# A change to a kernel

A Trainium2 kernel in raw Bass. Each change is traced through the code before it is run; then its result is given, and at the end why.

## The inputs

The reference program's inputs, by name, type and shape:

~~~text
r_user_rep: float32 [512, 512]
r_indices: int32 [512, 50]
L0_rec_item_embeddings: float32 [12500, 512]
L0_rec_W_fuse: float32 [1024, 512]
L0_rec_b_fuse: float32 [512]
L0_rec_W_proj: float32 [512, 12500]
L0_rec_b_proj: float32 [12500]
~~~

## The kernel

This version passes the check below. Parts that the changes do not touch are left out, as marked.

~~~python
from contextlib import ExitStack
import concourse.bass as bass
from concourse import mybir
P = 128
F32 = mybir.dt.float32
F32R = mybir.dt.float32r
I32 = mybir.dt.int32
ALU = mybir.AluOpType
ACT = mybir.ActivationFunctionType
AX_X = mybir.AxisListType.X
TILES = 4
HK = 4
CHUNK = 500
# ... lines 14 to 33 stand in the diff
def retrieval_scores(nc, user_t_in, indices, table, w_fuse, b_fuse, last_item, w_proj, b_proj, out):
    H, B = user_t_in.shape
    K = indices.shape[1] // TILES
    V = table.shape[0]
    CHUNKS = V // CHUNK
# ... lines 39 to 45 stand in the diff
    out_dram = out.rearrange("(t p) v -> t p v", p=P)
    out_pairs = out.rearrange("(q s p) v -> s p q v", q=2, s=2, p=P)
    with ExitStack() as ctx:
        def sb(name, shape, dt=F32):
            return ctx.enter_context(nc.sbuf_tensor(name, shape, dt))
        def sem(name):
            return ctx.enter_context(nc.semaphore(name))
        w_hi = sb("w_hi", [P, 2 * UNITS, 2, CHUNK], F32R)
# ... lines 54 to 64 left out
        out_sb = sb("out_sb", [P, OUT_SLOTS, CHUNK])
        key_left = sb("key_left", [P, 2, K])
        key_sorted = sb("key_sorted", [P, SORTED])
        mask = sb("mask", [P, TILES, SORTED])
        rows = sb("rows", [P, TILES, COLUMNS + 1], I32)
        lap_row = sb("lap_row", [P, TILES], I32)
        n_inner = sb("n_inner", [P, TILES])
        most = sb("most", [P, TILES])
        over = sb("over", [P, 2, TILES])
# ... lines 74 to 79 stand in the diff
            def fb(name, shape, dt=F32):
                return first.enter_context(nc.sbuf_tensor(name, shape, dt))
            w0_hi = fb("w0_hi", [P, HK, CHUNK], F32R)
            w0_lo = fb("w0_lo", [P, HK, CHUNK], F32R)
            ring = fb("ring", [P, RING, H])
# ... lines 85 to 87 left out
            wf_ret = fb("wf_ret", [P, HK, H])
            ret_t = fb("ret_t", [P, HK, P])
# ... lines 90 to 101 left out
        pair_out = [part_out[:, 0, :, :], part_out[:, 1, :, :], out_sb[:, 0:2, :]]
        pairs_ps = [ctx.enter_context(nc.psum_tensor(f"pair{i}", [P, 2, 512], F32)) for i in range(4)]
        banks = [pairs_ps[i // 2][:, i % 2, :] for i in range(8)]
        idx = out_sb[:, 0, 0:TILES * K].bitcast(I32)
        key = out_sb[:, 0, TILES * K:2 * TILES * K]
        flags = out_sb[:, 1, 0:TILES * K]
# ... lines 108 to 119 stand in the diff
        first_idx_landed = sem("first_idx_landed")
        idx_landed = sem("idx_landed")
        user_landed = [sem(f"user_landed{k}") for k in range(HK)]
# ... lines 123 to 130 left out
        bias_landed = [sem(f"bias_landed{s}") for s in range(BIAS_SLOTS)]
        out_stored = [sem(f"out_stored{s}") for s in range(OUT_SLOTS)]
        slot_landed = [sem(f"slot_landed{p}") for p in range(RING)]
# ... lines 134 to 139 stand in the diff
        ident_ready = sem("ident_ready")
        dve_step = sem("dve_step")
        rows_ready = sem("rows_ready")
        rest_ready = sem("rest_ready")
        counted = sem("counted")
        counts_moved = sem("counts_moved")
        laps_ready = sem("laps_ready")
        n_left_ready = sem("n_left_ready")
        mask_ready = sem("mask_ready")
        kept_ready = sem("kept_ready")
        added = sem("added")
        home_added = sem("home_added")
        last_added = sem("last_added")
        slot_summed = sem("slot_summed")
        user_fused = sem("user_fused")
        ret_turned = sem("ret_turned")
        ret_ready = sem("ret_ready")
        fused = sem("fused")
# ... lines 158 to 160 left out
        lo_ready = sem("lo_ready")
        projected = sem("projected")
        evacuated = sem("evacuated")
        first_evacuated = sem("first_evacuated")
# ... lines 165 to 181 left out
        sum_kept = sem("sum_kept")
        b_seeded = sem("b_seeded")
        c_seeded = sem("c_seeded")
# ... lines 185 to 193 stand in the diff
            return (w_hi, w_lo)[of][:, 2 * (c - 1) + k // 2, :, :]
        def chunk_rows(of, c, k):
            if c % RESIDENT == 0:
# ... lines 197 to 208 left out
            return {B11: b_block(i, 0, 0), B21: b_block(i, 1, 0), B22: b_block(i, 1, 1), T3: b_block(i, 0, 1),
                    T1: t_sums[:, 0, :, :], T2: t_sums[:, 1, :, :], T4: t_sums[:, 1, :, :]}[u]
        def units_made(i, u):
# ... lines 212 to 225 stand in the diff
            return wide_ps[(TURN_EVERY * t + c) % 3]
        def group_of(t, c):
            return TILES * c + t if c >= RESIDENT else RESIDENT * t + c
        def wait_evacuated(engine, g):
            if g < RESIDENT:
                engine.wait_ge(first_evacuated, g + 1)
# ... lines 232 to 234 left out
        @block.sync
        def _(sp):
# ... lines 237 to 243 stand in the diff
                sp.dma_start(bias[:, c % BIAS_SLOTS:c % BIAS_SLOTS + 1, 0:CHUNK],
                             bp_dram[:, c * CHUNK:(c + 1) * CHUNK].unsqueeze(1).to_broadcast([P, 1, CHUNK]))\
                  .then_inc(bias_landed[c % BIAS_SLOTS], 16)
            def store(t, c):
                g = group_of(t, c)
                wait_evacuated(sp, g)
                sp.dma_start(out_dram[t, :, c * CHUNK:(c + 1) * CHUNK], out_sb[:, g % OUT_SLOTS, :])\
                  .then_inc(out_stored[g % OUT_SLOTS], 16)
            sp.dma_start(idx[:, 0:K], indices[:, 0:K]).then_inc(first_idx_landed, 16)
            for k in range(HK):
                sp.dma_start(wf_user[:, k, :], wf_dram[0, :, k, :]).then_inc(wf_user_landed[k], 16)
                if k == 0:
                    sp.dma_start(idx[:, K:TILES * K], indices[:, K:TILES * K]).then_inc(idx_landed, 16)
            sp.dma_start(last_rows[:], last_item.to_broadcast([P, H])).then_inc(last_landed, 16)
            load_chunk(0)
            sp.wait_ge(total_zeroed, 1)
            for row in (0, LO_ROW):
                sp.dma_start(bias_rows[row:row + RESIDENT, :],
                             b_proj[0:RESIDENT * CHUNK].rearrange("(c n) -> c n", n=CHUNK))\
# ... lines 263 to 281 stand in the diff
            def load_pair(i):
                for j in range(2):
                    for k in range(2):
                        load_block(i, k, j)
            def load_pair_bias(i):
                for j in range(2):
                    c = pair_chunk(i, j)
                    sp.dma_start(pair_bias[i % 2][j].unsqueeze(1),
                                 bp_dram[:, c * CHUNK:(c + 1) * CHUNK].unsqueeze(1).to_broadcast([P, 1, CHUNK]))\
                      .then_inc(pair_bias_landed[i % 2][j], 16)
            def store_pair(i, n):
# ... lines 293 to 295 left out
                sp.wait_ge(pair_evacuated, e + 1)
                sp.dma_start(out_pairs[half, :, :, c * CHUNK:(c + 1) * CHUNK], pair_out[e % OUT_SLOTS])\
                  .then_inc(pair_stored[e % OUT_SLOTS], 16)
            for c in range(RESIDENT):
# ... lines 300 to 302 left out
                if c == 1:
                    sp.wait_ge(lo_ready, 2 * RESIDENT)
# ... lines 305 to 308 left out
            sp.wait_ge(f_ready, HK * TILES)
# ... lines 310 to 312 left out
            for c in range(RESIDENT):
                store(3, c)
                if c == 1:
                    sp.wait_ge(lo_ready, 2 * (RESIDENT + 1))
# ... lines 317 to 320 left out
                if c == 4:
                    sp.wait_ge(s_lo_ready, 2)
# ... lines 323 to 332 left out
            for i in range(ROUNDS):
                if i + 2 < ROUNDS:
                    sp.wait_ge(unit_lo, units_made(i, B22))
# ... lines 336 to 344 left out
            for q in range(2):
                sp.wait_ge(last_evacuated, q + 1)
                c = CHUNKS - 1
                sp.dma_start(out_dram[2 * q, :, c * CHUNK:(c + 1) * CHUNK], pair_out[(4 * ROUNDS - 1) % OUT_SLOTS][:, q, :])\
                  .then_inc(last_stored, 16)
            for s in range(OUT_SLOTS):
                sp.wait_ge(out_stored[s], 16 * len(range(s, TILES * (RESIDENT + 1), OUT_SLOTS)))
                sp.wait_ge(pair_stored[s], 16 * len(range(s, 4 * ROUNDS - 1, OUT_SLOTS)))
            sp.wait_ge(last_stored, 32)
        @block.gpsimd
        def _(pool):
# ... lines 356 to 361 stand in the diff
            def gather(to, column, **how):
                return nc.gpsimd.indirect_dma_start(
# ... lines 364 to 374 stand in the diff
                elif j > last_add(u):
                    pool.wait_ge(ret_turned, u + 1)
                else:
                    pool.wait_ge(added, adds_done(u, j))
            def gather_home(t):
                if t:
                    pool.wait_ge(home_added, t)
                gather(home[:], rows[:, t, 0:1]).then_inc(home_landed[t], 16)
            def more_laps(t):
# ... lines 384 to 409 stand in the diff
                act.dma_start(user_t[:, k, :], user_dram[k]).then_inc(user_landed[k], 16)
            def split_hi(c, halves=(0, 1)):
                for h in halves:
                    act.wait_ge(w_landed[raw_of(c)][h], 16 * raw_uses(c))
                    if c >= RESIDENT and h == 0:
                        act.wait_ge(projected, group_of(TILES - 1, c - RESIDENT) + 1)
                    nc.scalar.copy(chunk_unit(0, c, 2 * h), raws[raw_of(c)][:, 2 * h:2 * h + 2, :])\
                      .then_inc(hi_ready, 1)
            def keep(i):
                nc.scalar.activation(kept[i], ident[:], ACT.Copy, scale=mask[:, 0, DVE_FIRST + i + 1:DVE_FIRST + i + 2])\
                  .then_inc(kept_ready, 1)
            def mean(t):
                act.wait_ge(ret_turned, t + 1)
                if t:
                    act.wait_ge(fused, HK * t)
                for k in range(HK):
                    nc.scalar.mul(ret_t[:, k, :], turn_bank(t)[:, k * P:(k + 1) * P], 1.0 / K).then_inc(ret_ready, 1)
            def fused_hi(t, parts=range(HK)):
                for n in parts:
                    act.wait_ge(fused, HK * t + n + 1)
                    nc.scalar.activation(f_hi[:, t, n, :], fused_ps[n][:, t * P:(t + 1) * P], ACT.Identity,
                                         bias=bf_col[:, n:n + 1]).then_inc(f_hi_ready, 1)
            def keep_last(j):
                act.wait_ge(mask_ready, 2)
                act.wait_ge(fused, HK)
                nc.scalar.activation(ret_t[:, j, :], ident[:], ACT.Copy,
                                     scale=mask[:, 1, last_add(1) + j + 2:last_add(1) + j + 3]).then_inc(kept_ready, 1)
            def evacuate_first(c):
# ... lines 438 to 440 left out
                nc.scalar.copy(out_sb[:, c % OUT_SLOTS, :], group_bank(0, c)[:, 0:CHUNK]).then_inc(first_evacuated, 1)
            def store_first(c):
                act.wait_ge(first_evacuated, c + 1)
# ... lines 444 to 449 left out
            nc.scalar.copy(bias_pick, ident[:, 0:RESIDENT]).then_inc(bias_hi_ready, 1)
            act.wait_ge(bias_hi_ready, 1)
            nc.scalar.copy(bias_pick[LO_ROW:LO_ROW + RESIDENT, :],
                           ident[LO_ROW:LO_ROW + RESIDENT, LO_ROW:LO_ROW + RESIDENT]).then_inc(bias_hi_ready, 1)
# ... lines 454 to 457 left out
            split_hi(2, (0,))
            mean(0)
            split_hi(2, (1,))
            split_hi(3, (0,))
            act.wait_ge(bf_landed, 16)
            fused_hi(0)
            split_hi(3, (1,))
            for c in range(RESIDENT):
# ... lines 466 to 480 stand in the diff
            def s_hi_of(q):
                act.wait_ge(s_summed, q + 1)
                nc.scalar.copy(s_hi[:, q, :, :, :].rearrange("p a k n -> p (a k n)"),
                               s_sum[:, :, :].rearrange("p a n -> p (a n)")).then_inc(s_hi_ready, 1)
            def unit_hi_of(i, u):
                if u in (B11, B21):
                    act.wait_ge(pair_landed[pair_raw(i, 0)][u == B21], 16 * pair_loads(i))
                elif u == B22:
# ... lines 489 to 559 left out
        def _(dve):
            steps = [0]
            def then(instruction):
                steps[0] += 1
                instruction.then_inc(dve_step, 1)
                dve.wait_ge(dve_step, steps[0])
            def keys(a, b):
                here, raw = key[:, a:b], idx[:, a:b]
# ... lines 568 to 575 stand in the diff
                    if t == 0:
                        nc.vector.tensor_scalar(rows[:, t, 8 * n:8 * n + 8], top, -1.0, None, ALU.mult)\
                          .then_inc(rows_ready, 1)
                    rest = key_left[:, n % 2, :]
                    then(nc.vector.match_replace(out=rest, in_to_replace=top, in_values=src, imm_value=-float(LAST)))
                    src = rest
                if t:
                    nc.vector.tensor_scalar(rows[:, t, 0:SORTED], key_sorted[:], -1.0, None, ALU.mult)\
# ... lines 584 to 591 stand in the diff
                dve.wait_ge(rows_ready, SORTED // 8 + t)
# ... lines 593 to 616 stand in the diff
                if t == 0 and i == 0:
                    nc.vector.tensor_scalar(total_ps[:], here, mask[:, 0, 1:2], None, ALU.mult).then_inc(added, 1)
# ... lines 619 to 625 stand in the diff
                if i == last_add(t):
                    dve.wait_ge(ret_turned, t)
                nc.vector.scalar_tensor_tensor(total[:] if i == last_add(t) else total_ps[:], here,
                                               mask[:, t, i + 1:i + 2], total_ps[:], ALU.mult, ALU.add).then_inc(added, 1)
            def add_last(t):
                share = n_left[:, t:t + 1]
                if t == 0:
                    dve.wait_ge(added, adds_done(0, DVE_FIRST - 1))
                    nc.vector.scalar_tensor_tensor(total_ps[:], last_rows[:], share, total_ps[:], ALU.mult, ALU.add)\
# ... lines 635 to 638 left out
                else:
                    dve.wait_ge(added, adds_done(t - 1, last_add(t - 1)))
                nc.vector.tensor_scalar(total_ps[:], last_rows[:], share, None, ALU.mult).then_inc(last_added, 1)
# ... lines 642 to 655 stand in the diff
            def split_lo(c, halves=(0, 1)):
                for h in halves:
                    dve.wait_ge(hi_ready, 2 * c + h + 1)
                    raw, hi, lo = raws[raw_of(c)], chunk_unit(0, c, 2 * h), chunk_unit(1, c, 2 * h)
                    step = 1 if c < RESIDENT else 2
                    for k in range(0, 2, step):
                        m = nc.vector.tensor_tensor(lo[:, k:k + step, :], raw[:, 2 * h + k:2 * h + k + step, :],
                                                    hi[:, k:k + step, :].bitcast(F32), ALU.subtract)
                    m.then_inc(lo_ready, 1)
# ... lines 665 to 669 left out
            def fused_lo(t, parts=range(HK)):
                for n in parts:
                    dve.wait_ge(f_hi_ready, HK * t + n + 1)
                    nc.vector.scalar_tensor_tensor(f_lo[:, t, n, :], fused_ps[n][:, t * P:(t + 1) * P],
                                                   bf_col[:, n:n + 1], f_hi[:, t, n, :].bitcast(F32),
                                                   ALU.add, ALU.subtract).then_inc(f_ready, 1)
            def evacuate(t, c):
# ... lines 677 to 680 left out
                if c < RESIDENT:
                    ps, row = group_bank(t, c), bias[:, c, 0:CHUNK]
                    if t == 1:
                        dve.wait_ge(bias_landed[c], 16)
                else:
                    ps, row = single_ps[t], one_bias[:, 0:CHUNK]
                    if t == 0:
                        dve.wait_ge(one_bias_landed, 16)
                nc.vector.tensor_tensor(out_sb[:, g % OUT_SLOTS, :], ps[:, 0:CHUNK], row, ALU.add).then_inc(evacuated, 1)
# ... lines 690 to 692 left out
            def s_sums(q):
# ... lines 694 to 698 left out
                nc.vector.tensor_tensor(f_sum[:, :, :].rearrange("p a n -> p (a n)"),
                                        f_hi[:, 2 * q:2 * q + 2, :, :].rearrange("p t k n -> p (t k n)").bitcast(F32),
                                        f_lo[:, 2 * q:2 * q + 2, :, :].rearrange("p t k n -> p (t k n)").bitcast(F32),
                                        ALU.add).then_inc(f_summed, 1)
                dve.wait_ge(f_summed, q + 1)
                nc.vector.tensor_tensor(s_sum[:, 0, :], f_of[1][0], f_of[1][1], ALU.add).then_inc(s_step, 1)
                nc.vector.tensor_tensor(s_sum[:, 2, :], f_of[0][0], f_of[1][0], ALU.subtract)
                dve.wait_ge(s_step, 2 * q + 1)
                nc.vector.tensor_tensor(s_sum[:, 1, :], s_sum[:, 0, :], f_of[0][0], ALU.subtract).then_inc(s_step, 1)
                dve.wait_ge(s_step, 2 * q + 2)
                nc.vector.tensor_tensor(s_sum[:, 3, :], f_of[0][1], s_sum[:, 1, :], ALU.subtract).then_inc(s_summed, 1)
            def s_lo_of(q):
                dve.wait_ge(s_hi_ready, q + 1)
                nc.vector.tensor_tensor(s_lo[:, q, :, :, :].rearrange("p a k n -> p (a k n)"),
                                        s_sum[:, :, :].rearrange("p a n -> p (a n)"),
                                        s_hi[:, q, :, :, :].rearrange("p a k n -> p (a k n)").bitcast(F32),
                                        ALU.subtract).then_inc(s_lo_ready, 1)
# ... lines 716 to 740 left out
            def evacuate_pair(i, n):
                e = 4 * i + n
                if n == 0:
                    dve.wait_ge(c_done, i + 1)
                    dve.wait_ge(sum_kept, 3 * i + 1)
                    ps, with_it = c_ps, kept_sums[0]
                elif n == 1:
                    dve.wait_ge(b_done, 2 * i + 1)
                    dve.wait_ge(sum_kept, 3 * i + 3)
                    ps, with_it = b_ps, kept_sums[0]
                elif n == 2:
                    dve.wait_ge(a_done, 4 * i + 4)
                    ps, with_it = a_ps[i % 2], pair_bias[i % 2][0].unsqueeze(1).to_broadcast([P, 2, CHUNK])
                else:
                    dve.wait_ge(b_done, 2 * i + 2)
                    ps, with_it = b_ps, kept_sums[1]
                if e >= OUT_SLOTS:
                    dve.wait_ge(pair_stored[e % OUT_SLOTS], 16 * (e // OUT_SLOTS))
                elif e == 2:
                    for s in range(2):
# ... lines 761 to 766 stand in the diff
            dve.wait_ge(idx_landed, 16)
# ... lines 768 to 815 stand in the diff
                        elif c == 1:
                            s_lo_of(0)
                            split_lo(RESIDENT, (0,))
                        elif c == 2:
                            split_lo(RESIDENT, (1,))
                            s_sums(1)
                        elif c == 3:
                            unit_lo_of(0, B11)
                            s_lo_of(1)
                        elif c == 5:
                            t_sum(0, 1)
                            t_sum(0, 2)
                        elif c == 6:
                            t_sum(0, 3)
                            unit_lo_of(0, T2)
                        elif c == 7:
                            t_sum(0, 4)
# ... lines 833 to 839 stand in the diff
            unit_lo_of(0, T3)
            for t in range(TILES):
# ... lines 842 to 874 left out
            for q in range(2):
                dve.wait_ge(last_done, q + 1)
                nc.vector.tensor_tensor(pair_out[e % OUT_SLOTS][:, q, :], b_ps[:, q, 0:CHUNK], kept_sums[1][:, q, :],
                                        ALU.add).then_inc(last_evacuated, 1)
        @block.tensor
        def _(pe):
            def user_part(k):
# ... lines 882 to 889 stand in the diff
            def sum_in(rows_in, taken, first=False, last=False, ps=first_ps):
                for k in range(HK):
                    m = nc.tensor.matmul(ps[:, k * P:(k + 1) * P], rows_in[:, k * P:(k + 1) * P], taken,
                                         start=(first and k == 0), stop=last, skip_group_check=True)
                return m
            def turn_sum(t):
                wait_evacuated(pe, group_of(t - 1, RESIDENT - 3))
                if t == 1:
                    for j in range(PE_LAST):
                        i = last_add(1) + 1 + j
# ... lines 900 to 909 stand in the diff
            def fuse(t):
                if t == 0:
                    pe.wait_ge(wf_ret_landed, 16)
                for n in range(HK):
# ... lines 914 to 918 left out
                    m.then_inc(fused, 1)
            def project(t, c, ps, first=False, halfway=None, begun=False):
                for k in range(HK):
                    if (begun or c == RESIDENT and t == 0) and k % 2 == 0:
                        pe.wait_ge(lo_ready, 2 * c + k // 2 + 1)
# ... lines 924 to 928 left out
                    for f, w, begin in ((f_hi, hi, k == 0 and not begun), (f_hi, lo, False), (f_lo, hi, False)):
                        m = nc.tensor.matmul(ps[:, 0:CHUNK], f[:, t, k, :], w, start=begin,
                                             stop=(f is f_lo and k == HK - 1))
                m.then_inc(projected, 1)
            def project_resident(t, c, halfway=None):
# ... lines 934 to 969 stand in the diff
                    halfway = t + 1 if c == RESIDENT - 1 and t + 1 < TILES else None
                    project_resident(t, c, halfway)
# ... lines 972 to 975 left out
            def block_product(i, u, ps, rows_of, start=False, stop=False, pairs=range(2)):
                pe.wait_ge(unit_lo, units_made(i, u))
                for q in pairs:
                    for k in range(2):
                        f, f_rest = rows_of(q, k)
                        hi, lo = unit(0, i, u)[:, k, :], unit(1, i, u)[:, k, :]
                        nc.tensor.matmul(ps[:, q, 0:CHUNK], f, hi, start=start and k == 0, stop=False,
                                         skip_group_check=True)
                        nc.tensor.matmul(ps[:, q, 0:CHUNK], f, lo, start=False, stop=False, skip_group_check=True)
                        m = nc.tensor.matmul(ps[:, q, 0:CHUNK], f_rest, hi, start=False, stop=stop and k == 1,
                                             skip_group_check=True)
# ... lines 987 to 1043 left out
~~~

## The check

Each version is built for the chip and then run in the instruction-level simulator with its race detector on. The run must end, and the outputs must be finite and agree with the reference within bounds. A version can fail by a data race, a semaphore race, a deadlock, NaN or inf, wrong values, a read of memory that it has not written, or a refusal by the build. The simulator fills memory that was never written with NaN and refuses most reads of bytes that still belong to an earlier tile.

## Change 1, to the kernel above

~~~diff
--- before.py
+++ after.py
@@ -14,20 +14,22 @@
 RESIDENT = 8
 ROUNDS = 8
 UNITS = 7
-PASSING = 17
-STATIC = PASSING + 1
-BASE = STATIC + 1
+SLOTS = (11, 11, 17, 17)
+LISTING = 2
+LISTED = 7
 SORTED = 24
 RING = 9
-HOME_AT = 8
-LAPS_AT = 13
-DVE_FIRST = 11
-PE_FIRST = PASSING - DVE_FIRST
-PE_LAST = 3
-USER_PACE = 6
+USES = tuple(n + (t < LISTING) for t, n in enumerate(SLOTS))
+START = tuple(sum(USES[:t]) for t in range(TILES))
+HOME_AT = (4, 4, 8, 8)
+LAPS_AT = (8, 8, 13, 13)
+DVE_FIRST = 6
+PE_FIRST = SLOTS[0] - DVE_FIRST
+PE_LAST = 2
 AHEAD = 5
 TURN_EVERY = RESIDENT + 1
-HOME_AFTER = 12
+HOME_AFTER = (0, 5, 12, 12)
+FAR = 1024.0
 OUT_SLOTS = 3
 BIAS_SLOTS = 8
 LO_ROW = 32
@@ -39,7 +41,7 @@
     LAST = V - 1
     COLUMNS = SORTED + K
     assert B == TILES * P and H == HK * P and V % CHUNK == 0 and CHUNKS == RESIDENT + 1 + 2 * ROUNDS
-    assert BASE < SORTED < K and AHEAD + 2 * (RESIDENT - 2) == PASSING
+    assert max(SLOTS) + 2 < SORTED < K and AHEAD + 2 * (RESIDENT - 2) == SLOTS[-1] and SLOTS[0] + 2 + LISTED <= SORTED
     user_dram = user_t_in.rearrange("(k p) n -> k p n", p=P)
     wf_dram = w_fuse.rearrange("(s k p) n -> s p k n", s=2, p=P)
     bp_dram = b_proj.rearrange("(a v) -> a v", a=1)
@@ -74,6 +76,14 @@
         taken = sb("taken", [P, 2, TILES])
         laps_i = sb("laps_i", [1, TILES], I32)
         n_left = sb("n_left", [P, TILES])
+        extras = sb("extras", [P, LISTING])
+        too_many = sb("too_many", [P, LISTING])
+        offset = sb("offset", [P, LISTING])
+        spot = sb("spot", [P, LISTING, LISTED])
+        listing = sb("listing", [P, LISTING, LISTED, 2])
+        list_row = sb("list_row", [P, LISTING], I32)
+        list_token = sb("list_token", [P, LISTING])
+        ones = sb("ones", [P, 1])
         bf_col = sb("bf_col", [P, HK])
         ident = sb("ident", [P, P])
         with ExitStack() as first:
@@ -108,12 +118,19 @@
         bias_rows = total[:, 0:CHUNK]
         bias_split = f_lo[:, TILES - 1, :, :].rearrange("p k n -> p (k n)")[:, 0:CHUNK]
         bias_pick = f_hi[:, TILES - 1, 0, 0:RESIDENT]
-        kept = ([ret_t[:, k, :] for k in range(HK)] + [out_sb[:, 2, j * P:(j + 1) * P] for j in range(3)]
-                + [out_sb[:, 1, CHUNK - P:CHUNK]])
+        kept = [ret_t[:, k, :] for k in range(HK)] + [out_sb[:, 2, j * P:(j + 1) * P] for j in range(2)]
+        places = out_sb[:, 2, 2 * P:3 * P]
+        scratch = wf_ret[:, :, :].rearrange("p k n -> p (k n)")
+        spots = scratch[:, 0:LISTING * LISTED * P].rearrange("p (t j m) -> p t j m", t=LISTING, j=LISTED)
+        later = scratch[:, (LISTING * LISTED) * P:(LISTING * LISTED + 1) * P]
+        places_i = scratch[:, (LISTING * LISTED + 1) * P:(LISTING * LISTED + 2) * P].bitcast(I32)
+        token = listing[:, 0, 0, 1:2]
         fused_ps = banks[0:HK]
         total_ps = banks[4]
         wide_ps = banks[5:8]
         first_ps = wide_ps[2]
+        offset_ps = wide_ps[0][:, 0:2 * LISTING]
+        list_ps = wide_ps[1][:, 0:2 * LISTING]
         single_ps = banks[0:TILES]
         b_ps, c_ps = pairs_ps[0], pairs_ps[1]
         a_ps = pairs_ps[2:4]
@@ -134,6 +151,12 @@
         home_landed = [sem(f"home_landed{t}") for t in range(TILES)]
         lap_row_set = [sem(f"lap_row_set{t}") for t in range(TILES)]
         lap_ready = sem("lap_ready")
+        numbered = sem("numbered")
+        places_ready = sem("places_ready")
+        spots_ready = sem("spots_ready")
+        packed = sem("packed")
+        listed = sem("listed")
+        list_kept = sem("list_kept")
         padded = sem("padded")
         zeroed = sem("zeroed")
         total_zeroed = sem("total_zeroed")
@@ -185,9 +208,9 @@
         pair_evacuated = sem("pair_evacuated")
         pair_stored = [sem(f"pair_stored{s}") for s in range(OUT_SLOTS)]
         def raw_of(c):
-            return c if c < 4 else c % 2
+            return c % 4
         def raw_uses(c):
-            return 1 if c < 4 else c // 2
+            return c // 4 + 1
         def chunk_unit(of, c, k):
             if c % RESIDENT == 0:
                 return (w0_hi, w0_lo)[of][:, k:k + 2, :]
@@ -212,14 +235,16 @@
             return UNITS * i + u + 1
         def pair_loads(i):
             return i // 2 + 1
+        def static(t):
+            return SLOTS[t] + 1
         def place(t, i):
-            return (PASSING * t + i) % RING
+            return (START[t] + i) % RING
         def slot_uses(t, i):
-            return (PASSING * t + i) // RING + 1
+            return (START[t] + i) // RING + 1
         def last_add(t):
-            return PASSING - 1 - PE_LAST if t == 1 else PASSING - 1
+            return SLOTS[t] - 1 - PE_LAST if t == 1 else SLOTS[t] - 1
         def adds_done(t, i):
-            return (0, DVE_FIRST, DVE_FIRST + PASSING - PE_LAST, DVE_FIRST + 2 * PASSING - PE_LAST)[t] + i + 1
+            return (DVE_FIRST if t else 0) + sum(last_add(u) + 1 for u in range(1, t)) + i + 1
         def turn_bank(t):
             return wide_ps[(TURN_EVERY * t - 1) % 3] if t else first_ps
         def group_bank(t, c):
@@ -237,7 +262,7 @@
             def load_chunk(c):
                 for h in range(2):
                     if c >= 4:
-                        sp.wait_ge(lo_ready, 2 * (c - 4 if c < 6 else c - 2) + h + 1)
+                        sp.wait_ge(lo_ready, 2 * (c - 4) + h + 1)
                     sp.dma_start(raws[raw_of(c)][:, 2 * h:2 * h + 2, :], w_proj[c, :, 2 * h:2 * h + 2, :])\
                       .then_inc(w_landed[raw_of(c)][h], 16)
             def load_bias(c):
@@ -263,19 +288,16 @@
                   .then_inc(bias_rows_landed, 16)
             sp.dma_start(bf_col[:], b_fuse).then_inc(bf_landed, 16)
             load_chunk(1)
+            sp.wait_ge(packed, LISTING)
             sp.dma_start(wf_ret[:], wf_dram[1]).then_inc(wf_ret_landed, 16)
             sp.wait_ge(user_fused, 1)
-            load_chunk(2)
-            sp.wait_ge(slot_landed[place(0, PASSING - 1)], 16 * slot_uses(0, PASSING - 1))
-            for c in range(3, 8):
+            sp.wait_ge(slot_landed[place(0, SLOTS[0] - 1)], 16 * slot_uses(0, SLOTS[0] - 1))
+            for c in range(2, RESIDENT):
                 load_chunk(c)
-            for c in range(RESIDENT):
-                if c == RESIDENT - 3:
-                    sp.wait_ge(lo_ready, 8)
-                if c >= RESIDENT - 3:
-                    sp.wait_ge(first_evacuated, c + 1)
-                    for b in range(3 * (c - RESIDENT + 3), min(3 * (c - RESIDENT + 4), BIAS_SLOTS)):
-                        load_bias(b)
+            for b in range(BIAS_SLOTS):
+                if b % HK == 0:
+                    sp.wait_ge(lo_ready, 2 * (RESIDENT - 1 + b // HK))
+                load_bias(b)
             def load_block(i, k, j):
                 sp.dma_start(b_block(i, k, j), w_proj[pair_chunk(i, j), :, 2 * k:2 * k + 2, :])\
                   .then_inc(pair_landed[pair_raw(i, j)][k], 16)
@@ -356,6 +378,8 @@
             nc.gpsimd.memset(ident[:], 0.0).then_inc(zeroed, 1)
             nc.gpsimd.memset(rows[:, :, COLUMNS:COLUMNS + 1], 0).then_inc(padded, 1)
             nc.gpsimd.memset(total[:], 0.0).then_inc(total_zeroed, 1)
+            nc.gpsimd.iota(places_i, pattern=[[1, P]], base=1, channel_multiplier=0).then_inc(numbered, 1)
+            nc.gpsimd.iota(list_row[:, 0:1], pattern=[[0, 1]], base=1, channel_multiplier=1).then_inc(numbered, 1)
             pool.wait_ge(zeroed, 1)
             nc.gpsimd.affine_select(out=ident[:], in_=ident[:], compare_op=ALU.not_equal, fill=1.0, base=0,
                                     pattern=[[-1, P]], channel_multiplier=1).then_inc(ident_ready, 1)
@@ -364,11 +388,12 @@
                     out=to, out_offset=None, in_=table,
                     in_offset=bass.IndirectOffsetOnAxis(ap=column, axis=0), **how)
             def place_free(t, i):
-                q = PASSING * t + i - RING
+                q = START[t] + i - RING
                 if q < 0:
                     return
-                u, j = q // PASSING, q % PASSING
-                if u == 0 and j == PASSING - 1:
+                u = max(u for u in range(TILES) if START[u] <= q)
+                j = q - START[u]
+                if u == 0 and j == SLOTS[0]:
                     pool.wait_ge(ret_turned, 1)
                 elif u == 0 and j >= DVE_FIRST:
                     pool.wait_ge(slot_summed, j - DVE_FIRST + 1)
@@ -384,26 +409,28 @@
                 if t == 0:
                     pool.wait_ge(laps_ready, 1)
                 pool.wait_ge(rest_ready, t + 1)
-                laps = pool.value_load(laps_i[0:1, t:t + 1], min_val=2, max_val=COLUMNS - PASSING)
+                laps = pool.value_load(laps_i[0:1, t:t + 1], min_val=2, max_val=COLUMNS - SLOTS[t])
                 with pool.Fori(1, laps) as lap:
                     pool.wait_ge(lap_row_set[t], lap)
                     pool.wait_ge(home_landed[t], lap * 16)
                     pool.sem_inc(lap_ready, 1)
                     gather(home[:], lap_row[:, t:t + 1], compute_op=ALU.add).then_inc(home_landed[t], 16)
             for t in range(TILES):
-                for i in range(PASSING):
+                for i in range(USES[t]):
                     if t == 0 and (i == 0 or (i + 1) % 8 == 0):
                         pool.wait_ge(rows_ready, (i + 1) // 8 + 1)
                     elif i == 0:
                         pool.wait_ge(rows_ready, SORTED // 8 + t)
-                    if i == HOME_AT:
+                    if i == HOME_AT[t]:
                         gather_home(t)
-                    if i == LAPS_AT:
+                    if i == LAPS_AT[t]:
                         more_laps(t)
+                    if i == SLOTS[t]:
+                        pool.wait_ge(listed, t + 1)
                     place_free(t, i)
                     skip = {} if t == 0 and i < RING else {"bounds_check": LAST - 1, "oob_is_err": False}
-                    gather(ring[:, place(t, i), :], rows[:, t, i + 1:i + 2], **skip)\
-                        .then_inc(slot_landed[place(t, i)], 16)
+                    gather(ring[:, place(t, i), :], list_row[:, t:t + 1] if i == SLOTS[t] else rows[:, t, i + 1:i + 2],
+                           **skip).then_inc(slot_landed[place(t, i)], 16)
         @block.scalar
         def _(act):
             for k in range(HK):
@@ -466,15 +493,12 @@
                 if c == RESIDENT - 1:
                     mean(1)
                 evacuate_first(c)
-                if c == RESIDENT - 1:
-                    fused_hi(1)
                 if c < PE_LAST:
                     keep_last(c)
                 store_first(c)
                 if c < 4:
-                    split_hi(4 + c // 2, (c % 2,))
-                elif c < 6:
-                    split_hi(c + 2)
+                    split_hi(c + 4)
+            fused_hi(1)
             for t in range(2, TILES):
                 mean(t)
                 fused_hi(t)
@@ -568,8 +592,18 @@
                 then(nc.vector.tensor_scalar(here, raw, 0.0, float(V), ALU.is_lt, ALU.mult))
                 then(nc.vector.scalar_tensor_tensor(here, raw, float(LAST), here, ALU.min, ALU.add))
                 then(nc.vector.tensor_scalar(here, here, 0.0, -1.0, ALU.max, ALU.mult))
+            def number():
+                dve.wait_ge(numbered, 1)
+                then(nc.vector.tensor_copy(places, places_i))
+                dve.wait_ge(numbered, 2)
+                then(nc.vector.tensor_copy(listing[:, :, :, 1].rearrange("p t j -> p (t j)"),
+                                           list_row[:, 0:1].to_broadcast([P, LISTING * LISTED])))
+                nc.vector.tensor_scalar(ones[:], token, 0.0, None, ALU.is_gt).then_inc(places_ready, 1)
+                nc.vector.tensor_scalar(later, places, token, None, ALU.is_gt).then_inc(places_ready, 1)
+            def key_of(t):
+                return key[:, t * K:(t + 1) * K] if t < LISTING else rows[:, t, SORTED:COLUMNS].bitcast(F32)
             def sort(t):
-                src = key[:, t * K:(t + 1) * K]
+                src = key_of(t)
                 for n in range(SORTED // 8):
                     top = key_sorted[:, 8 * n:8 * n + 8]
                     then(nc.vector.max(top, src))
@@ -584,8 +618,11 @@
                       .then_inc(rows_ready, 1)
                 nc.vector.tensor_scalar(mask[:, t, :], key_sorted[:], -float(LAST), None, ALU.is_gt)\
                   .then_inc(mask_ready, 1)
-                nc.vector.tensor_scalar(lap_row[:, t:t + 1], key_sorted[:, STATIC:STATIC + 1], -1.0, None, ALU.mult)\
+                nc.vector.tensor_scalar(lap_row[:, t:t + 1], key_sorted[:, static(t):static(t) + 1], -1.0, None, ALU.mult)\
                   .then_inc(lap_row_set[t], 1)
+                if t < LISTING:
+                    then(nc.vector.tensor_scalar(listing[:, t, :, 0], key_sorted[:, static(t) + 1:static(t) + 1 + LISTED],
+                                                 float(LAST), None, ALU.add))
                 nc.vector.tensor_scalar(rows[:, t, SORTED:COLUMNS], src, -1.0, None, ALU.mult)\
                   .then_inc(rest_ready, 1)
                 dve.wait_ge(mask_ready, t + 1)
@@ -593,24 +630,58 @@
                 dve.wait_ge(rest_ready, t + 1)
             def count():
                 then(nc.vector.tensor_scalar(flags, key[:], -float(LAST), None, ALU.is_gt))
-                nc.vector.tensor_reduce(n_inner[:], flags.rearrange("p (t k) -> p t k", k=K), AX_X, ALU.add)\
+                then(nc.vector.tensor_reduce(n_inner[:], flags.rearrange("p (t k) -> p t k", k=K), AX_X, ALU.add))
+                nc.vector.tensor_scalar(extras[:], n_inner[:, 0:LISTING], -float(static(0) + 1), 0.0, ALU.add, ALU.max)\
                   .then_inc(counted, 1)
+                then(nc.vector.tensor_copy(rows[:, LISTING:TILES, SORTED:COLUMNS].bitcast(F32),
+                                           key[:, LISTING * K:TILES * K].rearrange("p (t k) -> p t k", k=K)))
             def count_columns():
+                first, rest = most[:, 0:LISTING], most[:, LISTING:TILES]
+                base = static(TILES - 1) + 1
                 dve.wait_ge(counts_moved, 1)
                 then(nc.vector.tensor_reduce(most[:], first_ps[:, :].rearrange("a (t p) -> a t p", p=P), AX_X, ALU.max))
-                nc.vector.tensor_scalar(over[:, 0, :], most[:], BASE + 0.5, float(SORTED - BASE), ALU.is_gt, ALU.mult)
-                then(nc.vector.tensor_scalar(over[:, 1, :], most[:], SORTED + 0.5, float(K), ALU.is_gt, ALU.mult))
-                then(nc.vector.scalar_tensor_tensor(most[:], over[:, 0, :], float(BASE), over[:, 1, :],
-                                                    ALU.add, ALU.add))
-                nc.vector.tensor_scalar(laps_i[:], most[0:1, :], float(PASSING), None, ALU.subtract).then_inc(laps_ready, 1)
+                nc.vector.tensor_scalar(over[:, 0, LISTING:TILES], rest, base + 0.5, float(SORTED - base),
+                                        ALU.is_gt, ALU.mult)
+                then(nc.vector.tensor_scalar(over[:, 0, 0:LISTING], first, static(0) + 1 + LISTED + 0.5, None, ALU.is_gt))
+                nc.vector.tensor_scalar(over[:, 1, LISTING:TILES], rest, SORTED + 0.5, float(K), ALU.is_gt, ALU.mult)
+                then(nc.vector.scalar_tensor_tensor(too_many[:], offset_ps[:, LISTING:2 * LISTING], P + 0.5,
+                                                    over[:, 0, 0:LISTING], ALU.is_gt, ALU.max))
+                nc.vector.scalar_tensor_tensor(offset[:], too_many[:], FAR, offset_ps[:, 0:LISTING], ALU.mult, ALU.add)
+                nc.vector.tensor_scalar(first, too_many[:], float(COLUMNS - static(0) - 1), float(static(0) + 1),
+                                        ALU.mult, ALU.add)
+                then(nc.vector.scalar_tensor_tensor(rest, over[:, 0, LISTING:TILES], float(base),
+                                                    over[:, 1, LISTING:TILES], ALU.add, ALU.add))
+                nc.vector.tensor_scalar(laps_i[:, 0:LISTING], most[0:1, 0:LISTING], float(SLOTS[0]), None, ALU.subtract)\
+                  .then_inc(laps_ready, 1)
+                nc.vector.tensor_scalar(laps_i[:, LISTING:TILES], most[0:1, LISTING:TILES], float(SLOTS[-1]), None,
+                                        ALU.subtract).then_inc(laps_ready, 1)
             def count_left():
+                then(nc.vector.tensor_tensor(taken[:, 1, :], n_inner[:], most[:], ALU.min))
                 then(nc.vector.tensor_scalar(taken[:, 0, :], n_inner[:], 1.0, None, ALU.max))
-                then(nc.vector.scalar_tensor_tensor(taken[:, 1, :], n_inner[:], float(STATIC), taken[:, 0, :],
-                                                    ALU.max, ALU.subtract))
+                for a, b in ((0, LISTING), (LISTING, TILES)):
+                    m = nc.vector.scalar_tensor_tensor(taken[:, 1, a:b], taken[:, 1, a:b], float(static(a)),
+                                                       taken[:, 0, a:b], ALU.max, ALU.subtract)
+                then(m)
                 nc.vector.scalar_tensor_tensor(n_left[:], taken[:, 1, :], float(K), most[:], ALU.add, ALU.subtract)\
                   .then_inc(n_left_ready, 1)
                 dve.wait_ge(n_left_ready, 1)
                 dve.wait_ge(last_landed, 16)
+            def list_spots(t):
+                then(nc.vector.scalar_tensor_tensor(spot[:, t, :], places[:, 0:LISTED], offset[:, t:t + 1],
+                                                    mask[:, t, static(t) + 1:static(t) + 1 + LISTED], ALU.add, ALU.mult))
+                nc.vector.tensor_tensor(spots[:, t, :, :], places.unsqueeze(1).to_broadcast([P, LISTED, P]),
+                                        spot[:, t, :].unsqueeze(2).to_broadcast([P, LISTED, P]), ALU.is_equal)\
+                  .then_inc(spots_ready, 1)
+            def list_rows(t):
+                dve.wait_ge(packed, t + 1)
+                nc.vector.tensor_scalar(list_row[:, t:t + 1], list_ps[:, 2 * t:2 * t + 1], -1.0, float(LAST),
+                                        ALU.mult, ALU.add).then_inc(listed, 1)
+                then(nc.vector.tensor_copy(list_token[:, t:t + 1], list_ps[:, 2 * t + 1:2 * t + 2]))
+            def list_taken(t):
+                if t:
+                    dve.wait_ge(fused, HK)
+                nc.vector.tensor_scalar(ret_t[:, PE_LAST, :] if t else kept[PE_FIRST], places, list_token[:, t:t + 1],
+                                        None, ALU.is_equal).then_inc(list_kept, 1)
             def add(t, i):
                 here = ring[:, place(t, i), :]
                 dve.wait_ge(slot_landed[place(t, i)], 16 * slot_uses(t, i))
@@ -619,7 +690,7 @@
                     return
                 if i == 0:
                     dve.wait_ge(last_added, t + 1)
-                elif t and i == HOME_AFTER + 1:
+                elif t and i == HOME_AFTER[t] + 1:
                     dve.wait_ge(home_added, t + 1)
                 else:
                     dve.wait_ge(added, adds_done(t, i - 1))
@@ -642,14 +713,14 @@
             def add_home(t):
                 if t == 0:
                     dve.wait_ge(padded, 1)
-                laps = dve.value_load(laps_i[0:1, t:t + 1], min_val=2, max_val=COLUMNS - PASSING)
+                laps = dve.value_load(laps_i[0:1, t:t + 1], min_val=2, max_val=COLUMNS - SLOTS[t])
                 if t == 0:
                     dve.wait_ge(last_added, 1)
                 else:
-                    dve.wait_ge(added, adds_done(t, HOME_AFTER))
+                    dve.wait_ge(added, adds_done(t, HOME_AFTER[t]))
                 with dve.Fori(1, laps) as lap:
                     dve.wait_ge(home_landed[t], lap * 16 + 16)
-                    nc.vector.tensor_copy(lap_row[:, t:t + 1], rows[:, t, bass.ds(lap + STATIC, 1)])\
+                    nc.vector.tensor_copy(lap_row[:, t:t + 1], rows[:, t, bass.ds(lap + static(t), 1)])\
                       .then_inc(lap_row_set[t], 1)
                 dve.wait_ge(home_landed[t], laps * 16)
                 nc.vector.tensor_tensor(total_ps[:] if t else total[:], total_ps[:], home[:], ALU.add).then_inc(home_added, 1)
@@ -761,6 +832,7 @@
                         dve.wait_ge(out_stored[s], 16 * len(range(s, TILES * (RESIDENT + 1), OUT_SLOTS)))
                 nc.vector.tensor_tensor(pair_out[e % OUT_SLOTS], ps[:, :, 0:CHUNK], with_it, ALU.add)\
                   .then_inc(pair_evacuated, 1)
+            number()
             dve.wait_ge(first_idx_landed, 16)
             keys(0, K)
             sort(0)
@@ -768,48 +840,61 @@
             keys(K, TILES * K)
             count()
             sort(1)
-            sort(2)
-            sort(3)
-            for i in range(5):
-                add(0, i)
             count_columns()
+            list_spots(0)
+            add(0, 0)
+            add(0, 1)
+            list_rows(0)
+            list_taken(0)
+            add(0, 2)
+            add(0, 3)
+            list_spots(1)
+            add(0, 4)
+            add(0, 5)
             bias_lo()
-            add(0, 5)
-            add(0, 6)
-            split_lo(0, (0,))
-            add(0, 7)
-            add(0, 8)
-            split_lo(0, (1,))
-            add(0, 9)
-            add(0, 10)
             count_left()
             add_last(0)
-            split_lo(1, (0,))
-            dve.wait_ge(laps_ready, 1)
+            dve.wait_ge(laps_ready, 2)
             add_home(0)
-            split_lo(1, (1,))
+            split_lo(0)
+            list_rows(1)
+            split_lo(1)
             add_last(1)
-            split_lo(2)
+            fused_lo(0, (0, 1))
+            split_lo(2, (0,))
+            fused_lo(0, (2, 3))
+            split_lo(2, (1,))
+            list_taken(1)
+            split_lo(3)
+            sort(2)
             add(1, 0)
-            fused_lo(0, (0, 1))
-            split_lo(3, (0,))
-            fused_lo(0, (2, 3))
-            split_lo(3, (1,))
-            for i in range(1, 5):
+            add(1, 1)
+            split_lo(4)
+            add(1, 2)
+            add(1, 3)
+            split_lo(5)
+            add(1, 4)
+            add(1, 5)
+            add_home(1)
+            split_lo(6)
+            for i in range(6, last_add(1) + 1):
                 add(1, i)
+            split_lo(7)
             for t in range(TILES):
                 for c in range(RESIDENT):
-                    if t + 1 < TILES and c < RESIDENT - 2:
-                        for i in range(AHEAD + 2 * c, min(AHEAD + 2 * c + 1, last_add(t + 1)) + 1):
-                            add(t + 1, i)
-                        if AHEAD + 2 * c + 1 == HOME_AFTER:
+                    if t + 1 < TILES and t and c < RESIDENT - 2:
+                        add(t + 1, AHEAD + 2 * c)
+                        add(t + 1, AHEAD + 2 * c + 1)
+                        if AHEAD + 2 * c + 1 == HOME_AFTER[t + 1]:
                             add_home(t + 1)
-                    if t == 0 and c in (0, 1, 2, RESIDENT - 2):
-                        split_lo(min(c + 4, RESIDENT - 1))
+                    if t == 1 and c == 0:
+                        sort(3)
                     if t + 2 < TILES and c >= RESIDENT - 2:
                         if c == RESIDENT - 2:
                             add_last(t + 2)
                         add_pair(t + 2, 2 * (c - RESIDENT + 2))
+                    if c == RESIDENT - 1 and t == 0:
+                        fused_lo(t + 1)
                     if t == TILES - 1:
                         if c == 0:
                             s_sums(0)
@@ -833,7 +918,7 @@
                             unit_lo_of(0, B21)
                     if t:
                         evacuate(t, c)
-                    if c == RESIDENT - 1 and t + 1 < TILES:
+                    if c == RESIDENT - 1 and t in (1, 2):
                         fused_lo(t + 1)
                 if t + 2 < TILES:
                     add(t + 2, 4)
@@ -882,8 +967,6 @@
                 pe.wait_ge(user_landed[k], 16)
                 pe.wait_ge(wf_user_landed[k], 16)
                 for n in range(HK):
-                    if k == HK - 1:
-                        pe.wait_ge(slot_landed[place(0, USER_PACE + n)], 16 * slot_uses(0, USER_PACE + n))
                     m = nc.tensor.matmul(fused_ps[n][:, :], wf_user[:, k, n * P:(n + 1) * P], user_t[:, k, :],
                                          start=(k == 0), stop=(k == HK - 1))
                 return m
@@ -900,10 +983,13 @@
                         pe.wait_ge(kept_ready, PE_FIRST + j + 1)
                         pe.wait_ge(slot_landed[place(1, i)], 16 * slot_uses(1, i))
                         sum_in(ring[:, place(1, i), :], ret_t[:, j, :], first=(j == 0), ps=turn_bank(1))
+                    pe.wait_ge(list_kept, 2)
+                    pe.wait_ge(slot_landed[place(1, SLOTS[1])], 16 * slot_uses(1, SLOTS[1]))
+                    sum_in(ring[:, place(1, SLOTS[1]), :], ret_t[:, PE_LAST, :], ps=turn_bank(1))
                     pe.wait_ge(added, adds_done(1, last_add(1)))
                     sum_in(total[:], ident[:], last=True, ps=turn_bank(1)).then_inc(ret_turned, 1)
                     return
-                pe.wait_ge(added, adds_done(t, PASSING - 1))
+                pe.wait_ge(added, adds_done(t, last_add(t)))
                 for k in range(HK):
                     m = nc.tensor.transpose(turn_bank(t)[:, k * P:(k + 1) * P], total[:, k * P:(k + 1) * P], ident[:])
                 m.then_inc(ret_turned, 1)
@@ -934,36 +1020,51 @@
                 g = group_of(t, c)
                 if t and c < 2:
                     wait_evacuated(pe, g - 2)
-                elif g >= 3 and not (t and c == 2):
+                elif g >= 3:
                     wait_evacuated(pe, g - 3)
                 if g == 0:
                     pe.wait_ge(bias_lo_ready, 1)
+                    pe.wait_ge(listed, LISTING)
                 if t == 0:
                     nc.tensor.matmul(group_bank(t, c)[:, 0:CHUNK],
                                      bias_pick[:, c:c + 1].to_broadcast([P, P]),
                                      bias_split, start=True, stop=False)
                 project(t, c, group_bank(t, c), first=(c == 0), halfway=halfway, begun=(t == 0))
             def sum_slot(i):
-                pe.wait_ge(kept_ready, i - DVE_FIRST + 1)
+                if i < SLOTS[0]:
+                    pe.wait_ge(kept_ready, i - DVE_FIRST + 1)
+                else:
+                    pe.wait_ge(list_kept, 1)
                 pe.wait_ge(slot_landed[place(0, i)], 16 * slot_uses(0, i))
-                return sum_in(ring[:, place(0, i), :], kept[i - DVE_FIRST], first=(i == DVE_FIRST), last=(i == PASSING - 1))
+                return sum_in(ring[:, place(0, i), :], kept[i - DVE_FIRST], first=(i == DVE_FIRST), last=(i == SLOTS[0]))
+            def pack_list(t):
+                pe.wait_ge(spots_ready, t + 1)
+                for j in range(LISTED):
+                    m = nc.tensor.matmul(list_ps[:, 2 * t:2 * t + 2], spots[:, t, j, :], listing[:, t, j, :],
+                                         start=(j == 0), stop=(j == LISTED - 1), skip_group_check=True)
+                m.then_inc(packed, 1)
             user_part(0)
-            user_part(1)
             pe.wait_ge(ident_ready, 1)
             pe.wait_ge(counted, 1)
             for t in range(TILES):
-                m = nc.tensor.matmul(first_ps[:, t * P:(t + 1) * P], n_inner[:, t:t + 1].to_broadcast([P, P]), ident[:],
-                                     start=True, stop=True)
-            m.then_inc(counts_moved, 1)
+                nc.tensor.matmul(first_ps[:, t * P:(t + 1) * P], n_inner[:, t:t + 1].to_broadcast([P, P]), ident[:],
+                                 start=True, stop=True)
+            pe.wait_ge(places_ready, 2)
+            nc.tensor.matmul(offset_ps[:, 0:LISTING], later, extras[:], start=True, stop=True)
+            nc.tensor.matmul(offset_ps[:, LISTING:2 * LISTING], ones[:, 0:1].to_broadcast([P, P]), extras[:],
+                             start=True, stop=True).then_inc(counts_moved, 1)
+            user_part(1)
+            pack_list(0)
             user_part(2)
+            pack_list(1)
             user_part(3).then_inc(user_fused, 1)
-            pe.wait_ge(laps_ready, 1)
-            for i in range(DVE_FIRST, PASSING):
-                if i == PASSING - 1:
+            pe.wait_ge(laps_ready, 2)
+            for i in range(DVE_FIRST, USES[0]):
+                if i == SLOTS[0]:
                     pe.wait_ge(home_added, 1)
                     sum_in(total[:], ident[:])
                 m = sum_slot(i)
-                m.then_inc(slot_summed if i < PASSING - 1 else ret_turned, 1)
+                m.then_inc(slot_summed if i < SLOTS[0] else ret_turned, 1)
             fuse(0)
             for t in range(TILES):
                 for c in range(RESIDENT):
~~~

### Trace

1. Hunks in order.
- Constants: `SLOTS = (11, 11, 17, 17)` gives USES (12, 12, 17, 17) and START (0, 12, 24, 41). DVE_FIRST 6, PE_FIRST 5, PE_LAST 2.
- New SBUF tensors: `extras`, `too_many`, `offset`, `spot`, `listing`, `list_row`, `list_token`, `ones`.
- Aliases: `kept` shrinks to six. `places` is `out_sb[:, 2, 256:384]`. `spots`, `later` and `places_i` lie in `wf_ret`; `offset_ps` and `list_ps` lie in `wide_ps[0]` and `wide_ps[1]`.
- New semaphores: `numbered`, `places_ready`, `spots_ready`, `packed`, `listed`, `list_kept`.
- `raw_of` becomes `c % 4`; `place`, `slot_uses`, `last_add` and `adds_done` become per tile.
- sync: chunk waits, `packed` before `wf_ret`, bias loads paced by `lo_ready`.
- gpsimd: two iotas, `place_free`, one listed gather for each of tiles 0 and 1.
- scalar: `split_hi(c + 4)`, `fused_hi(1)` moved after the loop.
- vector: `number`, `list_spots`, `list_rows`, `list_taken`, sorts from `rows`, a new main order.
- tensor: offset matmuls, `pack_list`, list slots in the sums, changed waits.

2. Scratch size: `spots` takes 2*7*128 = 1792 floats, `later` ends at 1920, `places_i` at 2048. `wf_ret` has 4*512 = 2048, an exact fit. The load of `wf_ret` waits `sp.wait_ge(packed, LISTING)`. The last `packed` matmul follows the read of `later` on TensorE, where matmuls complete in program order, and follows `spots_ready` 2, after which VectorE touches no scratch. `places_i` is copied out under `then` first. This reuse is ordered.

3. Raw buffers: chunks 0, 4, 8 use raw 0, and `raw_uses` gives 1, 2, 3. Chunk 4 waits `lo_ready` 1 and 2, the split of chunk 0. Bias rows 0 to 3 wait 14 (chunk 6, raw 2) and rows 4 to 7 wait 16 (chunk 7, raw 3). The line that places `bias` is left out; the counts suit raws 2 and 3.

4. Ring: (0,9) gives q=0 and waits `added` 1. (0,11) waits `listed` 1, then q=2 and `added` 3. (1,3) is q=6 with `slot_summed` 1, (1,7) is q=10 with 5, and (1,8) is q=11, j=11, with `ret_turned` 1. (1,9) is q=12 with `added` 7. For tile 2, q=21 to 23 are j=9 to 11 of tile 1, above `last_add(1)` = 8, so they wait `ret_turned` 2. `adds_done(2, i)` is 6+9+i+1. All are met by earlier work.

5. Could the lap loop hang? Pool enters `more_laps(0)` before i=8. VectorE needs only slots 0 to 5 before `add_home(0)`, and `list_spots(1)` comes earlier too. For tile 1, Pool stops at i=8 and VectorE calls `add_home(1)` after `add(1, 5)`. No cycle.

6. List PSUM: `pack_list(1)` starts a group in the bank that `list_rows(0)` reads. It waits `spots_ready` 2, which VectorE raises after `list_rows(0)` has ended under `then`. `start=True` clears bits and keeps data, so the t=0 columns survive. Is the `list_token` copy of t=1, issued after `listed` 2, safe from project(0,1), which writes `wide_ps[1]`? project(0,0) reads `f_lo`, made by `fused_lo(0, ...)` after `list_rows(1)`; the `f_ready` wait itself is in left-out lines. No fault is shown.

7. `list_taken(1)` writes `ret_t[:, 2, :]`. fuse(0) reads it, and `dve.wait_ge(fused, HK)` precedes the write. `keep_last` writes only columns 0 and 1. `turn_sum(1)` waits `list_kept` 2. The write is sound.

8. `list_taken(1)` also reads `places`, in out_sb slot 2. Who overwrites slot 2 first? ScalarE does: `nc.scalar.copy(out_sb[:, c % OUT_SLOTS, :], ...)` with c=2 covers columns 0 to 499, so 256:384 are included. What orders it after the read?

VectorE order is `split_lo(2, (1,))`, then `list_taken(1)`, then `split_lo(3)`. `lo_ready` goes 1, 2 (chunk 0), 3, 4 (chunk 1), 5, and reaches 6 at `split_lo(2, (1,))`. So 6 is raised before `list_taken(1)` is issued.

TensorE in project(0,2) has `begun` true and waits `lo_ready` 2*2+1 = 5 at k=0 and 6 at k=2, then raises `projected` to 3. `wait_evacuated` applies only from g=3, and `pe.wait_ge(listed, LISTING)` at g=0 is met by `list_rows(1)`, earlier still. `list_kept` 2 is awaited only in `turn_sum(1)`, at the halfway of c=7.

9. Does ScalarE's own order close it? Before evacuate_first(2) it runs `keep_last(0)` and `keep_last(1)` (`mask_ready` 2, `fused` 4), `split_hi(4)` and `split_hi(5)`. Chunk 5 loads behind `lo_ready` 3 and 4. All of these precede `list_taken(1)`. Lines 438 to 440 of `evacuate_first` are left out, but they are untouched by the change, so they cannot name `list_kept`. A wait there on `projected` 3 follows only `lo_ready` 6. The next VectorE increment after the read, `lo_ready` 7, is needed on TensorE first by project(0,3).

10. Was slot 2 safe otherwise? `kept[4]` and `kept[5]` are read by TensorE before fuse(0), so they precede project(0,2) in matmul order. Only `places` has a reader on another engine that lives this long. The engines run independently and only semaphores order them, as the Trainium skill's overview states. In likely timing the read, 128 elements, finishes before six 500-column matmuls, so the values would come out right. The pair remains unordered.

11. Remaining: `sort(2)` and `sort(3)` read `rows[:, t, SORTED:COLUMNS]`, filled in `count`, and overwrite it only at the end. `add(1, 6)` waits `home_added` 2, after `add_home(1)`. `laps_ready` 2 guards `first_ps` before the sums. Nothing else found.

12. Weighing: the one fault is the VectorE read of `places` in `list_taken(1)` against the ScalarE write of out_sb slot 2 in evacuate_first(2), with no printed semaphore between them. The simulator's race detector should report it before any value goes wrong. The doubt lies in left-out lines and in how strictly the detector treats a pair that timing keeps apart. Forecast: a data race.

Verdict before the run: it fails with a data race (chance of passing: 24 in 100).

### Result

The version failed with a data race.

~~~text
RaceCondition: Single-core race (core 0)
WRITE(out_sb) without proper synchronization with prior op READ(out_sb) which is DVE instruction #90, but this WRITE is only synchronized with DVE instructions through #89.
Prior Instruction I-1294 : DVE TensorScalarPtr wait:S[fused]>=4 out=[dt.float32@ret_t_set+256:[[512, 128], [1, 128]]] in=[dt.float32@out_sb_set+1256:[[1500, 128], [1, 128]], dt.float32@list_token_set+1:[[2, 128], [1, 1]]] op0=AluOpType.is_equal reverse0=False op1=AluOpType.bypass reverse1=False apply_transpose=False is_tensor_scalar_addr=False is_scalar_tensor_tensor=False is_tensor_tensor_scan=False negate_second_output=False  update:S[list_kept]++1
Current Instruction I-721 : ACT TensorCopy wait:S[projected]>=3 out=[dt.float32@out_sb_set+1000:[[1500, 128], [1, 500]]] in=[dt.float32@pair3_set+512:[[1024, 128], [1, 500]]]  update:S[first_evacuated]++1
~~~

## Why change 1 failed

Another version passed the same check. Against the failing version:

~~~diff
--- before.py
+++ after.py
@@ -863,8 +863,8 @@
             fused_lo(0, (0, 1))
             split_lo(2, (0,))
             fused_lo(0, (2, 3))
+            list_taken(1)
             split_lo(2, (1,))
-            list_taken(1)
             split_lo(3)
             sort(2)
             add(1, 0)
~~~

The message pairs two accesses to `out_sb` slot 2. I-1294 is `list_taken(1)`. It reads `places` at offset 1256, that is 2*500 + 256, for 128 columns. I-721 is the ScalarE copy in `evacuate_first(2)`. It writes from 1000 for 500 columns and waits only `projected` >= 3.

That count comes from `project(0, 2)`, whose last VectorE wait is `lo_ready` 2*2 + 2/2 + 1 = 6. `split_lo(2, (1,))` raises 6 before `list_taken(1)` is issued. The write is therefore ordered through DVE #89 (likely that increment), and the read is #90. The read raises only `list_kept` to 2, which first matters in `turn_sum(1)`, during chunk 7.

The repair moves `list_taken(1)` ahead of `split_lo(2, (1,))`. The increment to 6 then follows the read in VectorE's in-order stream, and `projected` 3 carries that order to ScalarE. This cures the race through an existing semaphore.

The deciding rule, stated in the Trainium skill's overview and enforced by the message, is that engines are ordered only by semaphores. A chip has no such order either. However, six 500-column matmuls lie between the increment and the write, so a wrong value looks unlikely there (not run). In the kernel before the change slot 2 held only `kept` blocks, which TensorE read ahead of its own `project(0, 2)`; `places` did not exist.

The trace in hindsight. The forecast was right. Step 8 decided it: it set `lo_ready` 6 against `projected` 3 and found `list_taken(1)` issued after the increment. Step 9 ruled out ScalarE's own order, and step 10 left `places` as the one exposed reader. Recounted, the scratch end of 2048, the bias waits 14 and 16, the ring cases q=0, 2, 6, 10, 11, 12, and the chunk waits all hold. 

Step 9 inferred what left-out lines of `evacuate_first` could hold; the message confirms `wait:S[projected]>=3`. Step 6 leaned on an unprinted `f_ready` wait. The repaired version's pass, with the same `list_rows` order, settles that doubt for the simulator only. The trace named no second fault.

To carry over. When a change keeps a new constant in a buffer that another engine later overwrites, find the last semaphore count that the overwriter inherits from the reading engine, and check that the last read is issued before that increment.
